# Linear-attention branch: normaliser carried as extra columns of V and the state, with regrouped output matmuls, PSUM banks and scaling

A Trainium2 kernel in raw Bass, reviewed for correctness before it was run.

## The reference

~~~python
import numpy as np
import jax
import jax.numpy as jnp
def _softmax(x, axis=-1):
    return jax.nn.softmax(x, axis=axis)
def _gelu(x):
    return jax.nn.gelu(x, approximate=True)
def _silu(x):
    return jax.nn.silu(x)
def _sigmoid(x):
    return jax.nn.sigmoid(x)
def _layernorm(x, axis=-1, eps=1e-05):
    m = jnp.mean(x, axis=axis, keepdims=True)
    v = jnp.var(x, axis=axis, keepdims=True)
    return (x - m) / jnp.sqrt(v + eps)
def _scatter_add(tgt, idx, src, axis=0):
    return tgt.at[idx].add(src)
def _segment_sum(src, seg, n):
    return jax.ops.segment_sum(src, seg, n)
kernel_name = 'mk_seq_preln_d1_jaxref_r8_412ad1'
def setup_inputs(seed: int=0):
    np.random.seed(seed)
    _w = jnp.asarray
    def _L0_attn_setup():
        import jax, jax.numpy as jnp
        import numpy as np
        HIDDEN = 256
        N_HEADS = 16
        HEAD_DIM = HIDDEN // N_HEADS
        def rotate_half(x):
            x1, x2 = jnp.split(x, 2, axis=-1)
            return jnp.concatenate([-x2, x1], axis=-1)
        key = jax.random.key(seed)
        k0, k1, k2, k3, k4 = jax.random.split(key, 5)
        B, S = (1, 256)
        scale = 1.0 / np.sqrt(HIDDEN)
        return {'hidden_states': jax.random.normal(k0, (B, S, HIDDEN), dtype=jnp.float32), 'Wq': jax.random.normal(k1, (HIDDEN, HIDDEN), dtype=jnp.float32) * scale, 'Wk': jax.random.normal(k2, (HIDDEN, HIDDEN), dtype=jnp.float32) * scale, 'Wv': jax.random.normal(k3, (HIDDEN, HIDDEN), dtype=jnp.float32) * scale, 'Wo': jax.random.normal(k4, (HIDDEN, HIDDEN), dtype=jnp.float32) * scale, 'gate': jnp.zeros((1, N_HEADS, 1, 1), dtype=jnp.float32)}
    _L0_attn_in = _L0_attn_setup()
    def _L0_ffn_setup():
        import jax, jax.numpy as jnp
        import numpy as np
        B, S, H, F, E, K = (2, 128, 256, 688, 8, 2)
        key = jax.random.key(seed)
        k0, k1, k2, k3, k4 = jax.random.split(key, 5)
        x = jax.random.normal(k0, (B, S, H), dtype=jnp.float32)
        router_w = jax.random.normal(k1, (E, H), dtype=jnp.float32) * 0.02
        gate_w = jax.random.normal(k2, (E, F, H), dtype=jnp.float32) * 0.02
        up_w = jax.random.normal(k3, (E, F, H), dtype=jnp.float32) * 0.02
        down_w = jax.random.normal(k4, (E, H, F), dtype=jnp.float32) * 0.02
        return {'x': x, 'router_w': router_w, 'gate_w': gate_w, 'up_w': up_w, 'down_w': down_w}
    _L0_ffn_in = _L0_ffn_setup()
    _d = {'L0_attn_hidden_states': _L0_attn_in['hidden_states'], 'L0_attn_Wq': _L0_attn_in['Wq'], 'L0_attn_Wk': _L0_attn_in['Wk'], 'L0_attn_Wv': _L0_attn_in['Wv'], 'L0_attn_Wo': _L0_attn_in['Wo'], 'L0_attn_gate': _L0_attn_in['gate'], 'L0_ffn_router_w': _L0_ffn_in['router_w'], 'L0_ffn_gate_w': _L0_ffn_in['gate_w'], 'L0_ffn_up_w': _L0_ffn_in['up_w'], 'L0_ffn_down_w': _L0_ffn_in['down_w']}
    _x0 = _d['L0_attn_hidden_states']
    _d['L0_attn_hidden_states'] = jax.random.normal(jax.random.fold_in(jax.random.key(seed), 1), (1, 1024, 256), dtype=_x0.dtype)
    del _x0
    return _d
def reference(L0_attn_hidden_states, L0_attn_Wq, L0_attn_Wk, L0_attn_Wv, L0_attn_Wo, L0_attn_gate, L0_ffn_router_w, L0_ffn_gate_w, L0_ffn_up_w, L0_ffn_down_w):
    def _L0_attn_ref(hidden_states, Wq, Wk, Wv, Wo, gate):
        import jax, jax.numpy as jnp
        import numpy as np
        HIDDEN = 256
        N_HEADS = 16
        HEAD_DIM = HIDDEN // N_HEADS
        def rotate_half(x):
            x1, x2 = jnp.split(x, 2, axis=-1)
            return jnp.concatenate([-x2, x1], axis=-1)
        B, S, H = hidden_states.shape
        q = hidden_states @ Wq.T
        k = hidden_states @ Wk.T
        v = hidden_states @ Wv.T
        inv_freq = 1.0 / 10000.0 ** (jnp.arange(0, H, 2, dtype=jnp.float32) / H)
        t = jnp.arange(S, dtype=jnp.float32)
        freqs = t[:, None] * inv_freq[None, :]
        emb = jnp.concatenate([freqs, freqs], axis=-1)[None]
        cos, sin = (jnp.cos(emb), jnp.sin(emb))
        q = q * cos + rotate_half(q) * sin
        k = k * cos + rotate_half(k) * sin
        def split_heads(x):
            return x.reshape(B, S, N_HEADS, HEAD_DIM).transpose(0, 2, 1, 3)
        q, k, v = (split_heads(q), split_heads(k), split_heads(v))
        k_feat = jax.nn.elu(k) + 1.0
        memory = jnp.einsum('bhsd,bhse->bhde', k_feat, v)
        norm_term = k_feat.sum(axis=2)
        q_feat = jax.nn.elu(q) + 1.0
        mem_out = jnp.einsum('bhsd,bhde->bhse', q_feat, memory)
        denom = jnp.einsum('bhsd,bhd->bhs', q_feat, norm_term)[..., None]
        mem_out = mem_out / denom
        scale = 1.0 / jnp.sqrt(jnp.float32(HEAD_DIM))
        scores = jnp.einsum('bhqd,bhkd->bhqk', q, k) * scale
        attn = jnp.einsum('bhqk,bhkd->bhqd', jax.nn.softmax(scores, axis=-1), v)
        g = jax.nn.sigmoid(gate)
        combined = g * mem_out + (1.0 - g) * attn
        combined = combined.transpose(0, 2, 1, 3).reshape(B, S, H)
        return combined @ Wo.T
    def _L0_ffn_ref(x, router_w, gate_w, up_w, down_w):
        import jax, jax.numpy as jnp
        import numpy as np
        B, S, H, F, E, K = (2, 128, 256, 688, 8, 2)
        b, s, h = x.shape
        xf = x.reshape(-1, h)
        logits = xf @ router_w.T
        top_v, top_i = jax.lax.top_k(logits, K)
        probs = jax.nn.softmax(top_v.astype(jnp.float32), axis=-1).astype(logits.dtype)
        combine = jnp.sum(jax.nn.one_hot(top_i, E, dtype=x.dtype) * probs[..., None], axis=1)
        g = jnp.einsum('th,efh->etf', xf, gate_w)
        u = jnp.einsum('th,efh->etf', xf, up_w)
        y = jnp.einsum('etf,ehf->eth', jax.nn.silu(g) * u, down_w)
        out = jnp.einsum('te,eth->th', combine, y)
        return out.reshape(b, s, h)
    x = L0_attn_hidden_states
    x = x + _L0_attn_ref(_layernorm(x, axis=-1), L0_attn_Wq, L0_attn_Wk, L0_attn_Wv, L0_attn_Wo, L0_attn_gate)
    x = x + _L0_ffn_ref(_layernorm(x, axis=-1), L0_ffn_router_w, L0_ffn_gate_w, L0_ffn_up_w, L0_ffn_down_w)
    return x
_drawn_inputs = setup_inputs
def setup_inputs(seed=0):
    import zlib
    import numpy as np
    out = dict(_drawn_inputs(seed))
    spreads = {'L0_attn_gate': (0.0, 0.8)}
    factors = {'L0_ffn_router_w': 3.276,
     'L0_ffn_gate_w': 2.879,
     'L0_ffn_up_w': 2.855,
     'L0_ffn_down_w': 2.86}
    for name, (base, spread) in spreads.items():
        noise = np.random.default_rng([zlib.crc32(name.encode()), seed]).standard_normal(out[name].shape)
        drawn = base * np.exp(spread * noise) if base else spread * noise
        out[name] = jnp.asarray(drawn.astype(out[name].dtype))
    for name, factor in factors.items():
        out[name] = (out[name] * factor).astype(out[name].dtype)
    return out
~~~

## The kernel before

This version passed the check below.

Parts that the change does not touch are left out, as marked.

~~~python
from contextlib import ExitStack
import concourse.bass as bass
from concourse import mybir
from concourse.alu_op_type import AluOpType as ALU
import numpy as np
ACT = mybir.ActivationFunctionType
F32, BF16, U32, I32 = mybir.dt.float32, mybir.dt.bfloat16, mybir.dt.uint32, mybir.dt.int32
AX = mybir.AxisListType
P = 128
T, H, NH = 1024, 256, 16
HD = H // NH
TT, HB = T // P, H // P
HALF = T // 2
E, F, K = 8, 688, 2
FB = [P, P, P, P, 88, 88]
FO = [sum(FB[:i]) for i in range(len(FB))]
FN = F // 2
NTILE = (K * T + E * (P - 1)) // P
PAIRS = (NTILE - 1) // 2
NSLOT = (E * T) + P
ROW = H + 2
EPS = 1e-5
NQ = NH // 4
UNITS = 2 * NQ
STEPS = 32
GROUPS = 6
QPART = [0, 0, 1, 1, 0, 2]
KPART = [0, 1, 0, 1, 2, 0]
SROWS = GROUPS * HD
LEAD = 44
PEEL = 11
C_ID, C_MASK, C_TRI, C_LTI, C_J, C_IOTA = 0, 128, 256, 384, 448, 512
C_EVEN = C_IOTA + E
C_ROW0 = C_EVEN + PAIRS
C_PAD = C_ROW0 + NTILE + 1
C_TOK = C_PAD + 1
C_LIST = C_TOK + TT
C_TAU = C_LIST + E
NCONST = C_TAU + (NTILE + 1) * E
def constants():
# ... lines 41 to 47 left out
    c[:, C_J:C_J + E * E] = np.tile(np.arange(T // P) * P, E)
# ... lines 49 to 58 left out
def block_kernel(nc, x_d, w_d, rope_d, const_d, gate_d, router_d, gu_d, dn_d, out_d):
    ctx = ExitStack()
    with ctx:
        WORDS = 53200
        mem = ctx.enter_context(nc.sbuf_tensor("mem", [P, WORDS], F32))
        psum = ctx.enter_context(nc.psum_tensor("psum", [P, 8, 512], F32))
# ... lines 65 to 74 left out
        G = 0
# ... lines 76 to 92 left out
        A = E * HB * 2 * F
        dn = words(A, len(FB), E, H)
        kst = words(A, NQ, 4, T, dt=BF16)
        qst = words(A + 8192, 4, 4, HALF, dt=BF16)
        prob = words(A + 12288, 8, HALF)
        resid = words(A + 12288, 2, HB, HALF)
        at = [A + 16384]
        def keep(*shape, dt=F32, parts=P):
            n = int(np.prod(shape))
            n = n if dt != BF16 else (n + 1) // 2
            v = words(at[0], *shape, dt=dt, parts=parts)
            at[0] += n
            return v
        x = keep(TT, H)
        b_v = at[0]
        v = keep(TT, H)
        vst = keep(2, TT, 4, 32)
        lin = keep(TT, H)
        b_end = at[0]
        comb = keep(4, H)
        wo = keep(HB, H)
        const = keep(NCONST)
        xn2 = keep(4, K, ROW)
        ident_b = keep(P, dt=BF16)
        state = keep(HB, P + 8)
        stat = keep(TT, 6)
        mv = keep(TT, 2)
        rstd = keep(TT)
        gate = keep(NH)
        gate_e = keep(NH)
        gate_1 = keep(NH)
        omg = keep(NH)
        half_c = keep(TT)
        ones8 = keep(8)
        lin_den = keep(TT, HB, 8)
        lin_r = keep(TT, HB, 8)
        den_r = keep(4, 4)
        den_g = keep(4, 4)
        mx = keep(2, 16)
        mhl = keep(2, 16, dt=BF16)
        mT = keep(P, dt=BF16, parts=32)
        router = keep(HB, E)
        lg = keep(4, E)
        top = keep(4, 8)
        topi = keep(4, 8, dt=U32)
        topf = keep(4, K)
        onehot = keep(K, 4, E)
        chosen = keep(TT, E, dt=BF16)
        tri_b = keep(P, dt=BF16)
        ones_b = keep(P, dt=BF16)
# ... lines 143 to 176 left out
        parts_d = nc.dram_tensor("parts_d", [2, 3, H, T], BF16).ap()
        xg_d = nc.dram_tensor("xg_d", [NSLOT, ROW], F32).ap()
        sum_d = nc.dram_tensor("sum_d", [T + P, H], F32).ap()
        def sem(name):
            return ctx.enter_context(nc.semaphore(name))
        x_in = [sem(f"x_in{i}") for i in range(4)]
        w_in = [sem(f"w_in{i}") for i in range(3)]
        rope_in, const_in, gate_in, wo_in, router_in = (sem(n) for n in
            ("rope_in", "const_in", "gate_in", "wo_in", "router_in"))
        ones_set, kst_set, xg_set, xg_filled = (sem(n) for n in ("ones_set", "kst_set", "xg_set", "xg_filled"))
        identb_ready = sem("identb_ready")
        dve_step = sem("dve_step")
        var_ready, rstd_ready, xn_ready, xnT_ps, xnT_ready = (sem(n) for n in
            ("var_ready", "rstd_ready", "xn_ready", "xnT_ps", "xnT_ready"))
        qk_ps, rope_mul, rope_ready = sem("qk_ps"), sem("rope_mul"), sem("rope_ready")
        hi_ready, res_ready, mid_ready, lo_ready = (sem(n) for n in ("hi_ready", "res_ready", "mid_ready", "lo_ready"))
        part_out = [sem(f"part_out{i}") for i in range(4)]
        v_ps, v_ready = sem("v_ps"), sem("v_ready")
        neg_ready, relu_ready, nexp_ready, feat_ready = (sem(n) for n in
            ("neg_ready", "relu_ready", "nexp_ready", "feat_ready"))
        kft_ps, kft_ready, st_ps, st_ready, lin_ps, lin_read, lin_ready = (sem(n) for n in
            ("kft_ps", "kft_ready", "st_ps", "st_ready", "lin_ps", "lin_read", "lin_ready"))
        gexp_ready, gate_ready = sem("gexp_ready"), sem("gate_ready")
        k_in, q_in = sem("k_in"), sem("q_in")
        k0_in = sem("k0_in")
        sc_ps, max_ready, mhl_ready, mT_ps, mT_ready, mrow_in = (sem(n) for n in
            ("sc_ps", "max_ready", "mhl_ready", "mT_ps", "mT_ready", "mrow_in"))
        sct_ps, exp_ready, av_ps, osb_ready, v_staged = (sem(n) for n in
            ("sct_ps", "exp_ready", "av_ps", "osb_ready", "v_staged"))
        oT_ps, oT_read, mix_ready = sem("oT_ps"), sem("oT_read"), sem("mix_ready")
        combT_ps, combT_ready, wo_ps, x2_ready, xn2_ready, row_ready, xn2T_ps, xn2T_ready = (sem(n) for n in
            ("combT_ps", "combT_ready", "wo_ps", "x2_ready", "xn2_ready", "row_ready", "xn2T_ps", "xn2T_ready"))
        lg_ps, lg_read, top_ready, pexp_ready, chosen_ready, rank_ps, slot_ready, expert_ready = (sem(n) for n in
            ("lg_ps", "lg_read", "top_ready", "pexp_ready", "chosen_ready", "rank_ps", "slot_ready", "expert_ready"))
        sum_init, scattered = sem("sum_init"), sem("scattered")
        gu_in, dn_in = sem("gu_in"), sem("dn_in")
        xg_in = [sem("xg_in0"), sem("xg_in1")]
        xgT_ps, xgT_ready, gu_ps, silu_ready, hid_ready = (sem(n) for n in
# ... lines 215 to 218 left out
        QK_IDX = [(0, 0), (0, 1), (1, 0), (1, 1)]
# ... lines 220 to 224 left out
        ALL = STEPS * UNITS
        def attention(eng, steps):
            for t in range(PEEL):
                steps(0, t)
            with eng.Fori(0, NQ // 2) as i:
                for t in range(PEEL, 2 * STEPS + PEEL):
                    steps(i, t)
            for t in range(PEEL, NQ * STEPS):
                steps(NQ // 2, t)
        def bank(hf, idx):
            return idx if hf else 7
        POST = {NQ * STEPS + n: w for n, w in {
            13: ("combT", 0), 14: ("copy", 0), 15: ("combT", 1), 16: ("copy", 1),
            18: ("wo", 0), 19: ("add", 0), 27: ("wo", 1), 28: ("add", 1), 31: ("norm", 0),
            STEPS + 12: ("xn2T", 2), STEPS + 13: ("copy", 2), STEPS + 14: ("xn2T", 3),
            STEPS + 15: ("copy", 3), STEPS + 17: ("logits", 0), STEPS + 18: ("choose", 0),
            STEPS + 20: ("top", 0), STEPS + 28: ("rank", 0), STEPS + 29: ("place", 0)}.items()}
        def place(i, t):
            return 2 * i + t // STEPS, t % STEPS, 2 * STEPS * i + t
        block = ctx.enter_context(nc.Block())
        @block.sync
        def _(sp):
            for i in range(4):
                sp.dma_start(x[:, 2 * i:2 * i + 2, :], x_v[:, 2 * i:2 * i + 2, :]).then_inc(x_in[i], 16)
                if i == 1:
                    sp.dma_start(const, const_d).then_inc(const_in, 16)
            sp.dma_start(wqkv[:, 1], w_d[:, 1]).then_inc(w_in[1], 16)
            sp.dma_start(wo, w_d[:, 3]).then_inc(wo_in, 16)
            sp.dma_start(router, router_d).then_inc(router_in, 16)
            def parts_out(i):
                w, hf = QK_IDX[i]
                for s, ready in enumerate((hi_ready, mid_ready, lo_ready)):
                    sp.wait_ge(ready, i + 1)
                    sp.dma_start(pv[w, s][:, :, cols(hf)], parts[:, w, s, :, cols(hf)]).then_inc(part_out[i], 16)
            def k_stack(qd, done):
                for g in range(GROUPS):
                    src = parts_d[0, KPART[g]].rearrange("(q j r) t -> q r j t", j=4, r=HD)[qd]
                    sp.dma_start(kst[g * HD:(g + 1) * HD, qd], src).then_inc(done, 16)
            def q_stack(qd, hf, sl):
                for g in range(GROUPS):
                    src = parts_d[1, QPART[g]].rearrange("(q j r) t -> q r j t", j=4, r=HD)[qd]
                    sp.dma_start(qst[g * HD:(g + 1) * HD, sl], src[:, :, cols(hf)]).then_inc(q_in, 16)
            def max_rows(u, sl):
                sp.wait_ge(mT_ready, u + 1)
                for s in range(2):
                    dst = qst[SROWS + s:SROWS + s + 1, sl].rearrange("p j q -> p (j q)")
# ... lines 271 to 278 left out
            for qd in range(1, NQ):
                k_stack(qd, k_in)
                sp.wait_ge(k_in, 16 * GROUPS * qd)
                sp.wait_ge(q_in, 16 * GROUPS * qd)
                q_stack(qd, 0, qd)
            parts_out(3)
# ... lines 285 to 298 left out
            sp.dma_start(sum_d[T:], x[:, 0]).then_inc(sum_init, 16)
            sp.wait_ge(scattered, 16 * K * TT)
            sp.wait_ge(expert_ready, 2)
            def load_xg(t, par):
# ... lines 303 to 311 left out
                        sp.wait_ge(xgT_ready, t)
                        load_xg(t + 1, (r + 1) % 2)
            sp.wait_ge(y_added, 32 * pairs + 16)
            sp.dma_start(out_d.rearrange("o (p n) h -> p (o n h)", p=P),
                         sum_d[0:T].rearrange("(p n) h -> p (n h)", p=P)).then_inc(out_done, 16)
            sp.wait_ge(out_done, 16)
        @block.gpsimd
        def _(pool):
            pool.memset(half_c, -0.5).then_inc(ones_set, 1)
            pool.memset(ones8, 1.0).then_inc(ones_set, 1)
            pool.memset(vst.rearrange("p a n j c -> p (a n j c)"), 1.0).then_inc(ones_set, 1)
            pool.wait_ge(ones_set, 3)
            def reciprocal_root(c, n):
                pool.wait_ge(var_ready, n)
                nc.gpsimd.tensor_tensor(rstd[:, c], rstd[:, c], half_c[:, c], ALU.pow).then_inc(rstd_ready, 1)
            for g in range(4):
                reciprocal_root(slice(2 * g, 2 * g + 2), g + 1)
            for i, (w, hf) in enumerate(QK_IDX):
                o, c = (kT, qT)[w], cols(hf)
                pool.wait_ge(rope_mul, i + 1)
                nc.gpsimd.tensor_tensor(o[:, 0, c], tmp[:, 0], tmp[:, 1], ALU.subtract)
                nc.gpsimd.tensor_tensor(o[:, 1, c], tmp[:, 2], tmp[:, 3], ALU.add).then_inc(rope_ready, 1)
            tv = tmp.rearrange("p (b h) c -> p b (h c)", b=HB)
            for i, dst in enumerate((kfeat, qfeat)):
                pool.wait_ge(relu_ready, i + 1)
                pool.wait_ge(nexp_ready, i + 1)
                if i == 1:
                    pool.wait_ge(v_ps, 4)
                nc.gpsimd.tensor_tensor(dst, relu, tv, ALU.add).then_inc(feat_ready, 1)
            def stage_v(u, sl, qd):
                src = v.rearrange("p n (q c) -> p q n c", q=NQ)[:, qd].rearrange("p n (j c) -> p n j c", c=HD)
                nc.gpsimd.tensor_copy(vst[:, sl, :, :, 0:HD], src).then_inc(v_staged, 1)
            pool.wait_ge(v_ready, 4)
            stage_v(0, 0, 0)
            stage_v(1, 1, 1)
            pool.wait_ge(xg_set, 1)
            pool.wait_ge(lin_ps, 5)
            for i in range(4):
                pool.wait_ge(part_out[i], 48)
            def fill(lo, hi):
                pool.dma_start(xg_d[lo:hi].rearrange("(n p) h -> p n h", p=P),
                               xn2[:, 0, 0:1].to_broadcast([P, (hi - lo) // P, ROW])).then_inc(xg_filled, 16)
            for e in range(E):
                for m in range(2):
                    pool.wait_ge(av_ps, 4 * (e - e % 2) + 2 * (e % 2) + m + 1)
                    if m == 0:
                        fill(e * T, (e + 1) * T)
                    elif e < E - 1:
                        pool.dma_start(gu[:, e], gu_d[:, e]).then_inc(gu_in, 16)
                    else:
                        fill(E * T, NSLOT)
                if e in (2, 4, 6):
                    u = e // 2 + 1
                    stage_v(u, u % 2, u % NQ)
            pool.wait_ge(av_ps, 8 * NQ)
            stage_v(NQ + 1, (NQ + 1) % 2, 1)
            def scatter(hf):
# ... lines 369 to 402 left out
        def _(act):
            act.dma_start(wqkv[:, 0], w_d[:, 0]).then_inc(w_in[0], 16)
            act.dma_start(rope, rope_d).then_inc(rope_in, 16)
            act.dma_start(gate, gate_d.to_broadcast([P, NH])).then_inc(gate_in, 16)
            act.dma_start(wqkv[:, 2], w_d[:, 2]).then_inc(w_in[2], 16)
            act.wait_ge(gate_in, 16)
            nc.scalar.activation(gate_e, gate, ACT.Exp, scale=-1.0).then_inc(gexp_ready, 1)
            for hf in range(2):
                for b in range(HB):
                    act.wait_ge(xnT_ps, 2 * hf + b + 1)
                    nc.scalar.copy(xnT[:, b, cols(hf)], psum[:, 2 * hf + b]).then_inc(xnT_ready, 1)
            for i, (w, hf) in enumerate(QK_IDX):
                act.wait_ge(rope_ready, i + 1)
                nc.scalar.copy(parts[:, w, 0, :, cols(hf)], (kT, qT)[w][:, :, cols(hf)]).then_inc(hi_ready, 1)
                if i == 2:
                    act.wait_ge(v_ps, 2)
                    for j in range(2):
                        nc.scalar.copy(v[:, 2 * j:2 * j + 2], psum[:, j].rearrange("p (n c) -> p n c", n=2)).then_inc(v_ready, 1)
                act.wait_ge(res_ready, i + 1)
                nc.scalar.copy(parts[:, w, 1, :, cols(hf)], resid[:, i % 2]).then_inc(mid_ready, 1)
                if i == 2:
                    act.wait_ge(v_ps, 4)
                    for j in range(2, 4):
                        nc.scalar.copy(v[:, 2 * j:2 * j + 2], psum[:, j].rearrange("p (n c) -> p n c", n=2)).then_inc(v_ready, 1)
            for i in range(2):
                act.wait_ge(rope_mul, 4) if i == 0 else act.wait_ge(feat_ready, 1)
                nc.scalar.activation(relu, (kT, qT)[i], ACT.Relu).then_inc(relu_ready, 1)
                act.wait_ge(neg_ready, i + 1)
                nc.scalar.activation(tmp, tmp, ACT.Exp).then_inc(nexp_ready, 1)
            for i in range(4):
                b, g = i // 2, i % 2
                act.wait_ge(kft_ps, i + 1)
                nc.scalar.copy(kfeat_tok[:, 4 * g:4 * g + 4, b * P:(b + 1) * P],
                               psum[:, 4 + i].rearrange("p (n c) -> p n c", n=4)).then_inc(kft_ready, 1)
            def turned_copy(hf, n):
                if n < 2:
                    act.wait_ge(combT_ps, 2 * hf + n + 1)
                    nc.scalar.copy(combT[:, n], psum[:, bank(hf, n)]).then_inc(combT_ready, 1)
                else:
                    act.wait_ge(xn2T_ps, 2 * hf + n - 1)
                    nc.scalar.copy(xn2T[:, n - 2], psum[:, bank(hf, n + 2)]).then_inc(xn2T_ready, 1)
            def second_exp(hf):
                act.wait_ge(top_ready, hf + 1)
                nc.scalar.activation(pw_e, pw_d, ACT.Exp).then_inc(pexp_ready, 1)
            def osb_copy(u, par):
                act.wait_ge(av_ps, 8 * u + 8)
                nc.scalar.copy(osb[:, par], psum[:, 6]).then_inc(osb_ready, 1)
            def steps(i, t):
                u, r, n = place(i, t)
# ... lines 452 to 454 left out
                nc.scalar.activation(prob[:, t % 8], psum[:, 4 + t % 2], ACT.Exp,
                                     scale=HD ** -0.5).then_inc(exp_ready, 1)
                if r == 3 and t > 3:
                    osb_copy(u - 1, (t // STEPS - 1) % 2)
# ... lines 459 to 492 left out
        def _(dve):
            V = nc.vector
            chain = [0]
            def link(ins):
                chain[0] += 1
                ins.then_inc(dve_step, 1)
# ... lines 499 to 507 left out
            def normalise(i):
                dve.wait_ge(rstd_ready, i + 1)
                for n in (2 * i, 2 * i + 1):
                    V.tensor_scalar(xn[:, n], x[:, n], mv[:, n, 0:1], rstd[:, n:n + 1],
                                    ALU.subtract, ALU.mult).then_inc(xn_ready, 1)
            two = float(np.array(0xBF80BF80, np.uint32).view(np.float32))
            V.memset(mem[SROWS:SROWS + 2, A:A + 2 * NQ * T], two).then_inc(kst_set, 1)
            for i in range(4):
                dve.wait_ge(x_in[i], 16)
# ... lines 517 to 520 left out
            dve.wait_ge(const_in, 16)
            V.tensor_copy(ident_b, ident).then_inc(identb_ready, 1)
            V.tensor_copy(tri_b, const[:, C_TRI:C_TRI + P])
            V.memset(ones_b, 1.0)
            V.memset(xn2[:, 0, 0, 0:H + 1], 0.0)
            V.tensor_copy(xn2[:, 0, 0, H + 1:ROW].bitcast(U32), const[:, C_PAD:C_PAD + 1]).then_inc(xg_set, 1)
            dve.wait_ge(gexp_ready, 1)
            link(V.tensor_scalar(gate_1, gate_e, 1.0, None, ALU.add))
            link(V.reciprocal(gate, gate_1))
            link(V.tensor_tensor(omg, gate, gate_e, ALU.mult))
            dve.wait_ge(rope_in, 16)
            def split(i):
                w, hf = QK_IDX[i]
                dve.wait_ge(hi_ready, i + 1)
                V.tensor_tensor(resid[:, i % 2], (kT, qT)[w][:, :, cols(hf)], parts[:, w, 0, :, cols(hf)],
                                ALU.subtract).then_inc(res_ready, 1)
                dve.wait_ge(mid_ready, i + 1)
                V.tensor_tensor(parts[:, w, 2, :, cols(hf)], resid[:, i % 2], parts[:, w, 1, :, cols(hf)],
                                ALU.subtract).then_inc(lo_ready, 1)
            for i, (w, hf) in enumerate(QK_IDX):
                c, b = cols(hf), 4 + 2 * (i % 2)
                dve.wait_ge(qk_ps, i + 1)
# ... lines 543 to 546 left out
                V.tensor_tensor(tmp[:, 2], psum[:, b + 1], rope[:, 0, c], ALU.mult)
                V.tensor_tensor(tmp[:, 3], psum[:, b], rope[:, 1, c], ALU.mult).then_inc(rope_mul, 1)
                if i:
                    split(i - 1)
# ... lines 551 to 564 left out
            def max_turned(u):
                dve.wait_ge(mT_ps, u + 1)
                dve.wait_ge(mrow_in, 32 * u)
                V.tensor_copy(mT, psum[0:32, 7, 0:P // 2].bitcast(BF16)).then_inc(mT_ready, 1)
            tv = tmp.rearrange("p (b h) c -> p b (h c)", b=HB)
            def minimum(i):
                dve.wait_ge(rope_ready, 4)
                if i == 1:
                    dve.wait_ge(feat_ready, 1)
                V.tensor_scalar(tv, (kT, qT)[i], 0.0, None, ALU.min).then_inc(neg_ready, 1)
            def mask_state():
                dve.wait_ge(st_ps, 4)
                for b in range(HB):
                    V.tensor_tensor(state[:, b, 0:P], psum[:, 4, b * P:(b + 1) * P],
                                    const[:, C_MASK:C_MASK + P], ALU.mult)
                    ins = V.tensor_tensor(state[:, b, P:], psum[:, 5, b * 8:(b + 1) * 8],
                                          const[:, C_MASK:C_MASK + P:HD], ALU.mult)
                ins.then_inc(st_ready, 1)
            def lin_norm():
                dve.wait_ge(lin_ps, 1)
                V.tensor_copy(lin_den.rearrange("p n b h -> p (n b h)"), psum[:, 7, 0:TT * NH]).then_inc(lin_read, 1)
                dve.wait_ge(lin_read, 1)
                link(V.reciprocal(lin_r, lin_den))
                link(V.tensor_tensor(lin_den, lin_r, gate.rearrange("p (b h) -> p b h", b=HB).unsqueeze(1)
                                     .to_broadcast([P, TT, HB, 8]), ALU.mult))
            def lin_scale(j):
                dve.wait_ge(lin_ps, j + 2)
                by = lin_den[:, 2 * j:2 * j + 2].rearrange("p n b h -> p (n b h)")
                V.tensor_tensor(lin[:, 2 * j:2 * j + 2].rearrange("p n (h c) -> p (n h) c", c=HD),
                                psum[:, 4 + j].rearrange("p (h c) -> p h c", c=HD),
                                by.unsqueeze(2).to_broadcast([P, 2 * NH, HD]), ALU.mult).then_inc(lin_ready, 1)
            minimum(0)
            for s in range(LEAD):
                score_side(0, s)
                if s == 7:
                    minimum(1)
                if s == 37:
                    mask_state()
            lin_norm()
            for j in range(3):
                lin_scale(j)
            def mix(u, qd, hf):
                o = psum[:, 7].rearrange("p (b j c) -> p b j c", b=4, j=4)
                dve.wait_ge(oT_ps, u + 1)
                V.reciprocal(den_r, o[:, :, :, HD]).then_inc(oT_read, 1)
                dve.wait_ge(oT_read, 4 * u + 1)
                om = omg.rearrange("p (q j) -> p q j", q=NQ)[:, qd]
                V.tensor_tensor(den_g, den_r, om.unsqueeze(1).to_broadcast([P, 4, 4]), ALU.mult).then_inc(oT_read, 1)
                dve.wait_ge(oT_read, 4 * u + 2)
                dst = comb.rearrange("p n (q c) -> p q n c", q=NQ)[:, qd]
                V.tensor_tensor(dst.rearrange("p n (j c) -> p n j c", c=HD), o[:, :, :, 0:HD],
                                den_g.unsqueeze(3).to_broadcast([P, 4, 4, HD]), ALU.mult).then_inc(oT_read, 1)
                dve.wait_ge(oT_read, 4 * u + 3)
                src = lin[:, 4 * hf:4 * hf + 4].rearrange("p n (q c) -> p q n c", q=NQ)[:, qd]
                V.tensor_tensor(dst, dst, src, ALU.add).then_inc(oT_read, 1)
            def add_x(hf, n):
                dve.wait_ge(wo_ps, 2 * hf + n + 1)
# ... lines 622 to 625 left out
            def second_norm(hf):
# ... lines 627 to 631 left out
                for n in range(4):
                    m = 4 * hf + n
                    for k in range(K):
                        V.tensor_scalar(xn2[:, n, k, 0:H], x[:, m], mv[:, m, 0:1], rstd[:, m:m + 1],
                                        ALU.subtract, ALU.mult).then_inc(xn2_ready, 1)
            def choose(hf):
                dve.wait_ge(lg_ps, hf + 1)
# ... lines 639 to 653 left out
            def place_rows(hf):
                dve.wait_ge(pexp_ready, hf + 1)
                link(V.tensor_scalar(pw_s, pw_e, 1.0, None, ALU.add))
                link(V.reciprocal(xn2[:, :, 0, H], pw_s))
                V.tensor_tensor(xn2[:, :, 1, H], xn2[:, :, 0, H], pw_e, ALU.mult)
                for k in range(K):
                    V.tensor_copy(xn2[:, :, k, H + 1].bitcast(U32), const[:, C_TOK + 4 * hf:C_TOK + 4 * hf + 4])
                dve.wait_ge(rank_ps, hf + 1)
                link(V.tensor_tensor(pos, psum[:, bank(hf, 7), 0:4 * E].rearrange("p (n e) -> p n e", e=E),
                                     const[:, C_LIST:C_LIST + E].unsqueeze(1).to_broadcast([P, 4, E]), ALU.add))
                for k in range(K):
                    ins = V.tensor_tensor(sel[:, k], onehot[:, k], pos, ALU.mult)
                link(ins)
                link(V.tensor_reduce(slot_f, sel, AX.X, ALU.add))
                V.tensor_copy(slot[:, hf], slot_f).then_inc(slot_ready, 1)
            def steps(i, t):
                u, r, n = place(i, t)
                if t == 4:
                    lin_scale(3)
                if not (isinstance(n, int) and n + LEAD >= ALL):
                    score_side(i, t + LEAD)
                elif n + LEAD == ALL + 5:
                    max_turned(UNITS - 1)
                if r == 10 and t > 10:
                    unit = u - 1
                    mix(unit, (u + 3) % NQ, 0 if not isinstance(n, int) or unit < NQ else 1)
                if isinstance(n, int) and n in POST:
                    f, k = POST[n]
# ... lines 682 to 713 left out
            link(V.tensor_reduce(ex_n, tau_n, AX.X, ALU.add))
            V.tensor_scalar(ex_i, ex_f, float(E - 1), None, ALU.min).then_inc(expert_ready, 1)
            link(V.scalar_tensor_tensor(out=ex_r, in0=ex_n, scalar=-float(P), in1=const[:, C_ROW0:C_ROW0 + NTILE + 1],
                                        op0=ALU.mult, op1=ALU.add))
            link(V.scalar_tensor_tensor(out=ex_n, in0=ex_f, scalar=float(T), in1=ex_r, op0=ALU.mult, op1=ALU.add))
            V.tensor_scalar(row_i, ex_n, float(E * T), None, ALU.min).then_inc(expert_ready, 1)
            def xgT_copy(t, par):
                dve.wait_ge(xgT_ps, t + 1)
                V.tensor_copy(meta[:, par], xg[:, par, H:ROW].bitcast(U32))
                V.tensor_copy(xgT[:, par], psum[:, 7, 0:HB * P].rearrange("p (b c) -> p b c", b=HB)).then_inc(xgT_ready, 1)
            def hidden(t, par):
                dve.wait_ge(silu_ready, t + 1)
                V.tensor_tensor(hid[:, par].rearrange("p (b c) -> p b c", b=2),
                                act_g[:, par].rearrange("p (b c) -> p b c", b=2),
                                psum[:, 2:4, 0:FN], ALU.mult).then_inc(hid_ready, 1)
            def hidT_copy(t, par):
                dve.wait_ge(hidT_ps, t + 1)
# ... lines 731 to 752 left out
        def _(pe):
            def mm(*a, **k):
                return nc.tensor.matmul(*a, **k)
            pe.wait_ge(const_in, 16)
# ... lines 757 to 774 left out
            pe.wait_ge(xnT_ready, 4)
            for n in range(TT):
                for b in range(HB):
                    ins = mm(psum[:, n // 2, (n % 2) * H:(n % 2 + 1) * H], xnT[:, b, n * P:(n + 1) * P],
                             wqkv[:, 2, b], start=(b == 0), stop=(b == HB - 1))
                if n % 2:
                    ins.then_inc(v_ps, 1)
            def lin_turn(b, g):
                pe.wait_ge(feat_ready, 1)
                pe.wait_ge(rope_mul, 4)
                for n in range(4):
                    ins = nc.tensor.transpose(psum[:, 4 + 2 * b + g, n * P:(n + 1) * P],
                                              kfeat[:, b, (4 * g + n) * P:(4 * g + n + 1) * P], ident)
                ins.then_inc(kft_ps, 1)
            def lin_state(b, k):
                pe.wait_ge(kft_ready, 2 * b + 2)
                pe.wait_ge(ones_set, 2)
                for n in range(TT):
                    o, rhs = ((psum[:, 4, b * P:(b + 1) * P], v[:, n, b * P:(b + 1) * P]) if k == 0 else
                              (psum[:, 5, b * 8:(b + 1) * 8], ones8))
                    ins = mm(o, kfeat_tok[:, n, b * P:(b + 1) * P], rhs, start=(n == 0), stop=(n == TT - 1))
                ins.then_inc(st_ps, 1)
            def lin_norms():
                pe.wait_ge(feat_ready, 2)
                pe.wait_ge(st_ready, 1)
                pe.wait_ge(mT_ready, 1)
                for n in range(TT):
                    for b in range(HB):
                        ins = mm(psum[:, 7, (HB * n + b) * 8:(HB * n + b + 1) * 8],
                                 qfeat[:, b, n * P:(n + 1) * P], state[:, b, P:], start=True, stop=True)
                ins.then_inc(lin_ps, 1)
            def lin_out(j):
                if j == 3:
                    pe.wait_ge(lin_read, 1)
                for n in range(2):
                    for b in range(HB):
                        ins = mm(psum[:, 4 + j, (HB * n + b) * P:(HB * n + b + 1) * P],
                                 qfeat[:, b, (2 * j + n) * P:(2 * j + n + 1) * P], state[:, b, 0:P],
                                 start=True, stop=True)
                ins.then_inc(lin_ps, 1)
            def score(i, t):
                u, s, _ = place(i, t)
                k, kh = s // 2, s % 2
                j, qb = k // 4, k % 4
                pair = STEPS * i + t // 2
                if s == 0:
                    pe.wait_ge(q_in, 16 * GROUPS * (u + 1))
                if kh == 0 and t >= 4:
                    pe.wait_ge(max_ready, pair - 1)
                ins = mm(psum[:, 2 * (k % 2) + kh], qst[0:SROWS, u % 4, j, qb * P:(qb + 1) * P],
                         kst[0:SROWS, u % NQ, j, cols(kh)], start=True, stop=True)
                if kh:
                    ins.then_inc(sc_ps, 1)
# ... lines 828 to 831 left out
            def score_t(i, t):
# ... lines 833 to 838 left out
                mm(psum[:, 4 + t % 2], kst[0:SROWS + 2, u % NQ, j, kb * P:(kb + 1) * P],
                   qst[0:SROWS + 2, u % 4, j], start=True, stop=True).then_inc(sct_ps, 1)
            def product(i, g):
                u, kb = 2 * i + g // 8, g % 8
# ... lines 843 to 851 left out
            def turn_o(u, par):
                pe.wait_ge(osb_ready, u + 1)
                pe.wait_ge(mT_ready, u + 2 if not isinstance(u, int) else min(u + 2, UNITS))
                if isinstance(u, int) and u == NQ:
                    pe.wait_ge(x2_ready, 2)
# ... lines 857 to 861 left out
            def post(hf, f, k):
# ... lines 863 to 870 left out
                if f == "wo":
                    pe.wait_ge(combT_ready, 2 * hf + 2)
                    pe.wait_ge(wo_in, 16)
                    if k and not hf:
                        pe.wait_ge(mT_ready, NQ + 2)
                    for n in range(2):
                        for b in range(HB):
# ... lines 878 to 881 left out
                if f == "xn2T":
                    b = k - 2
                    pe.wait_ge(xn2_ready, 8 * (hf + 1))
                    if not hf:
                        pe.wait_ge(xn2T_ready, 1) if b else pe.wait_ge(oT_read, 4 * (NQ + 1))
                    for n in range(4):
                        ins = nc.tensor.transpose(psum[:, bank(hf, 4 + b), n * P:(n + 1) * P],
# ... lines 889 to 898 left out
                if f == "rank":
                    if not hf:
                        pe.wait_ge(mT_ready, NQ + 3)
                    pe.wait_ge(chosen_ready, hf + 1)
                    o = psum[:, bank(hf, 7), 0:4 * E]
# ... lines 904 to 910 left out
                    if hf:
                        for n in range(TT):
                            ins = mm(psum[:, 5, 0:E], ones_b, chosen[:, n], start=(n == 0), stop=(n == TT - 1))
                    ins.then_inc(rank_ps, 1)
            pe.wait_ge(kst_set, 1)
            pe.wait_ge(identb_ready, 1)
            pe.wait_ge(v_ready, 4)
            pe.wait_ge(k0_in, 16 * GROUPS)
            for s in range(LEAD):
                score(0, s)
                if s in (20, 22, 24, 26):
                    lin_turn((s - 20) // 4, (s - 20) // 2 % 2)
                if s in (28, 30, 32, 34):
                    lin_state((s - 28) // 4, (s - 28) // 2 % 2)
                if s == 36:
                    pe.wait_ge(kft_ready, 4)
                    turn_max(0)
                if s == 40:
                    lin_norms()
                if s > 40:
                    lin_out(s - 41)
            pe.wait_ge(lin_ready, 2)
            pe.wait_ge(ones_set, 3)
            def steps(i, t):
                u, r, n = place(i, t)
                score_t(i, t)
                if not (isinstance(n, int) and n + LEAD >= ALL):
                    score(i, t + LEAD)
                if t == 3:
                    lin_out(3)
                    pe.wait_ge(lin_ready, 3)
                if t % 4 == 1 and t > 1:
                    product(i, t // 4 - 1)
                if r == 8 and t > 8:
                    turn_o(u - 1, (t // STEPS - 1) % 2)
                if (t + LEAD) % STEPS == 3:
                    m = 2 * i + (t + LEAD) // STEPS - 1
                    if not (isinstance(n, int) and n + LEAD > ALL + 3):
                        pe.wait_ge(oT_read, 4 * (m - 1))
                        pe.wait_ge(lin_ready, 4)
                        if isinstance(m, int) and m == NQ + 1:
                            pe.wait_ge(x2_ready, 1)
                        if isinstance(m, int) and m == NQ + 2:
                            pe.wait_ge(lg_read, 1)
                        turn_max(m)
                if isinstance(n, int) and n in POST:
                    post(0, *POST[n])
            attention(pe, steps)
            product(NQ // 2, NQ * STEPS // 4 - 1)
            pe.wait_ge(oT_read, 4 * (UNITS - 1))
            turn_o(UNITS - 1, 1)
# ... lines 962 to 1000 left out
            turn_hidden(0, 0)
            pe.wait_ge(dn_in, 16 * len(FB))
            with pe.Fori(0, PAIRS) as i:
                with pe.If_lt(pe.to_reg(i), pairs):
# ... lines 1005 to 1011 left out
def kernel(**inputs):
# ... lines 1013 to 1031 left out
    args = [nc.dram_tensor(n, a.shape, mybir.dt.from_np(a.dtype), kind="ExternalInput").ap()
            for n, a in arrays.items()]
    args.append(nc.dram_tensor("out", [1, T, H], F32, kind="ExternalOutput").ap())
# ... lines 1035 to 1037 left out
~~~

## The change

The denominator of the linear-attention branch no longer has its own matmuls. Each 128-wide block of `v` gains eight columns of ones, so the state matmul yields the memory and the key sum together, and one matmul per (token tile, feature block) yields the numerator and its eight denominators side by side. The sixteen output blocks of 136 columns go three to a PSUM bank, in six groups over banks 4 to 7. DVE takes the reciprocal, applies the gate and scales each group, with the last two groups issued in the first steps of the attention pipeline.

~~~diff
--- before.py
+++ after.py
@@ -104,9 +104,9 @@
             at[0] += n
             return v
         x = keep(TT, H)
         b_v = at[0]
-        v = keep(TT, H)
+        v = keep(TT, HB, P + 8)
         vst = keep(2, TT, 4, 32)
         lin = keep(TT, H)
         b_end = at[0]
         comb = keep(4, H)
@@ -122,11 +122,11 @@
         gate_e = keep(NH)
         gate_1 = keep(NH)
         omg = keep(NH)
         half_c = keep(TT)
-        ones8 = keep(8)
-        lin_den = keep(TT, HB, 8)
-        lin_r = keep(TT, HB, 8)
+        gate_2 = keep(2, NH)
+        lin_r = keep(3, 8)
+        lin_g = keep(3, 8)
         den_r = keep(4, 4)
         den_g = keep(4, 4)
         mx = keep(2, 16)
         mhl = keep(2, 16, dt=BF16)
@@ -193,10 +193,10 @@
         part_out = [sem(f"part_out{i}") for i in range(4)]
         v_ps, v_ready = sem("v_ps"), sem("v_ready")
         neg_ready, relu_ready, nexp_ready, feat_ready = (sem(n) for n in
             ("neg_ready", "relu_ready", "nexp_ready", "feat_ready"))
-        kft_ps, kft_ready, st_ps, st_ready, lin_ps, lin_read, lin_ready = (sem(n) for n in
-            ("kft_ps", "kft_ready", "st_ps", "st_ready", "lin_ps", "lin_read", "lin_ready"))
+        kft_ps, kft_ready, st_ps, st_ready, lin_ps, lin_ready = (sem(n) for n in
+            ("kft_ps", "kft_ready", "st_ps", "st_ready", "lin_ps", "lin_ready"))
         gexp_ready, gate_ready = sem("gexp_ready"), sem("gate_ready")
         k_in, q_in = sem("k_in"), sem("q_in")
         k0_in = sem("k0_in")
         sc_ps, max_ready, mhl_ready, mT_ps, mT_ready, mrow_in = (sem(n) for n in
@@ -230,8 +230,11 @@
                 for t in range(PEEL, 2 * STEPS + PEEL):
                     steps(i, t)
             for t in range(PEEL, NQ * STEPS):
                 steps(NQ // 2, t)
+        LW = P + 8
+        LIN = [list(range(g, min(g + 3, HB * TT))) for g in range(0, HB * TT, 3)]
+        LIN_BANK = [4, 5, 6, 7, 6, 7]
         def bank(hf, idx):
             return idx if hf else 7
         POST = {NQ * STEPS + n: w for n, w in {
             13: ("combT", 0), 14: ("copy", 0), 15: ("combT", 1), 16: ("copy", 1),
@@ -317,9 +320,9 @@
             sp.wait_ge(out_done, 16)
         @block.gpsimd
         def _(pool):
             pool.memset(half_c, -0.5).then_inc(ones_set, 1)
-            pool.memset(ones8, 1.0).then_inc(ones_set, 1)
+            pool.memset(v[:, :, :, P:].rearrange("p n b c -> p (n b) c"), 1.0).then_inc(ones_set, 1)
             pool.memset(vst.rearrange("p a n j c -> p (a n j c)"), 1.0).then_inc(ones_set, 1)
             pool.wait_ge(ones_set, 3)
             def reciprocal_root(c, n):
                 pool.wait_ge(var_ready, n)
@@ -338,15 +341,16 @@
                 if i == 1:
                     pool.wait_ge(v_ps, 4)
                 nc.gpsimd.tensor_tensor(dst, relu, tv, ALU.add).then_inc(feat_ready, 1)
             def stage_v(u, sl, qd):
-                src = v.rearrange("p n (q c) -> p q n c", q=NQ)[:, qd].rearrange("p n (j c) -> p n j c", c=HD)
+                c = qd % 2 * 4 * HD
+                src = v[:, :, qd // 2, c:c + 4 * HD].rearrange("p n (j c) -> p n j c", c=HD)
                 nc.gpsimd.tensor_copy(vst[:, sl, :, :, 0:HD], src).then_inc(v_staged, 1)
             pool.wait_ge(v_ready, 4)
             stage_v(0, 0, 0)
             stage_v(1, 1, 1)
             pool.wait_ge(xg_set, 1)
-            pool.wait_ge(lin_ps, 5)
+            pool.wait_ge(lin_ps, len(LIN))
             for i in range(4):
                 pool.wait_ge(part_out[i], 48)
             def fill(lo, hi):
                 pool.dma_start(xg_d[lo:hi].rearrange("(n p) h -> p n h", p=P),
@@ -416,15 +420,17 @@
                 nc.scalar.copy(parts[:, w, 0, :, cols(hf)], (kT, qT)[w][:, :, cols(hf)]).then_inc(hi_ready, 1)
                 if i == 2:
                     act.wait_ge(v_ps, 2)
                     for j in range(2):
-                        nc.scalar.copy(v[:, 2 * j:2 * j + 2], psum[:, j].rearrange("p (n c) -> p n c", n=2)).then_inc(v_ready, 1)
+                        nc.scalar.copy(v[:, 2 * j:2 * j + 2, :, 0:P],
+                                       psum[:, j].rearrange("p (n b c) -> p n b c", n=2, b=HB)).then_inc(v_ready, 1)
                 act.wait_ge(res_ready, i + 1)
                 nc.scalar.copy(parts[:, w, 1, :, cols(hf)], resid[:, i % 2]).then_inc(mid_ready, 1)
                 if i == 2:
                     act.wait_ge(v_ps, 4)
                     for j in range(2, 4):
-                        nc.scalar.copy(v[:, 2 * j:2 * j + 2], psum[:, j].rearrange("p (n c) -> p n c", n=2)).then_inc(v_ready, 1)
+                        nc.scalar.copy(v[:, 2 * j:2 * j + 2, :, 0:P],
+                                       psum[:, j].rearrange("p (n b c) -> p n b c", n=2, b=HB)).then_inc(v_ready, 1)
             for i in range(2):
                 act.wait_ge(rope_mul, 4) if i == 0 else act.wait_ge(feat_ready, 1)
                 nc.scalar.activation(relu, (kT, qT)[i], ACT.Relu).then_inc(relu_ready, 1)
                 act.wait_ge(neg_ready, i + 1)
@@ -526,8 +532,10 @@
             V.tensor_copy(xn2[:, 0, 0, H + 1:ROW].bitcast(U32), const[:, C_PAD:C_PAD + 1]).then_inc(xg_set, 1)
             dve.wait_ge(gexp_ready, 1)
             link(V.tensor_scalar(gate_1, gate_e, 1.0, None, ALU.add))
             link(V.reciprocal(gate, gate_1))
+            for k in range(2):
+                V.tensor_copy(gate_2[:, k], gate)
             link(V.tensor_tensor(omg, gate, gate_e, ALU.mult))
             dve.wait_ge(rope_in, 16)
             def split(i):
                 w, hf = QK_IDX[i]
@@ -572,38 +580,35 @@
                 if i == 1:
                     dve.wait_ge(feat_ready, 1)
                 V.tensor_scalar(tv, (kT, qT)[i], 0.0, None, ALU.min).then_inc(neg_ready, 1)
             def mask_state():
-                dve.wait_ge(st_ps, 4)
-                for b in range(HB):
-                    V.tensor_tensor(state[:, b, 0:P], psum[:, 4, b * P:(b + 1) * P],
-                                    const[:, C_MASK:C_MASK + P], ALU.mult)
-                    ins = V.tensor_tensor(state[:, b, P:], psum[:, 5, b * 8:(b + 1) * 8],
-                                          const[:, C_MASK:C_MASK + P:HD], ALU.mult)
-                ins.then_inc(st_ready, 1)
-            def lin_norm():
-                dve.wait_ge(lin_ps, 1)
-                V.tensor_copy(lin_den.rearrange("p n b h -> p (n b h)"), psum[:, 7, 0:TT * NH]).then_inc(lin_read, 1)
-                dve.wait_ge(lin_read, 1)
-                link(V.reciprocal(lin_r, lin_den))
-                link(V.tensor_tensor(lin_den, lin_r, gate.rearrange("p (b h) -> p b h", b=HB).unsqueeze(1)
-                                     .to_broadcast([P, TT, HB, 8]), ALU.mult))
+                dve.wait_ge(st_ps, 2)
+                src = psum[:, 4, 0:HB * LW].rearrange("p (b c) -> p b c", b=HB)
+                mask = const[:, C_MASK:C_MASK + P]
+                V.tensor_tensor(state[:, :, 0:P], src[:, :, 0:P], mask.unsqueeze(1).to_broadcast([P, HB, P]), ALU.mult)
+                V.tensor_tensor(state[:, :, P:], src[:, :, P:], mask[:, 0:P:HD].unsqueeze(1).to_broadcast([P, HB, 8]),
+                                ALU.mult).then_inc(st_ready, 1)
             def lin_scale(j):
-                dve.wait_ge(lin_ps, j + 2)
-                by = lin_den[:, 2 * j:2 * j + 2].rearrange("p n b h -> p (n b h)")
-                V.tensor_tensor(lin[:, 2 * j:2 * j + 2].rearrange("p n (h c) -> p (n h) c", c=HD),
-                                psum[:, 4 + j].rearrange("p (h c) -> p h c", c=HD),
-                                by.unsqueeze(2).to_broadcast([P, 2 * NH, HD]), ALU.mult).then_inc(lin_ready, 1)
+                g0, m = LIN[j][0], len(LIN[j])
+                dve.wait_ge(lin_ps, j + 1)
+                src = psum[:, LIN_BANK[j], 0:m * LW].rearrange("p (g c) -> p g c", g=m)
+                link(V.reciprocal(lin_r[:, 0:m], src[:, :, P:]))
+                g = gate_2.rearrange("p a (b h) -> p (a b) h", h=8)[:, g0 % HB:g0 % HB + m]
+                link(V.tensor_tensor(lin_g[:, 0:m], lin_r[:, 0:m], g, ALU.mult))
+                V.tensor_tensor(lin.rearrange("p n (b h c) -> p (n b) h c", b=HB, c=HD)[:, g0:g0 + m],
+                                src[:, :, 0:P].rearrange("p g (h c) -> p g h c", c=HD),
+                                lin_g[:, 0:m].unsqueeze(3).to_broadcast([P, m, 8, HD]), ALU.mult).then_inc(lin_ready, 1)
             minimum(0)
             for s in range(LEAD):
                 score_side(0, s)
                 if s == 7:
                     minimum(1)
-                if s == 37:
+                if s == 35:
                     mask_state()
-            lin_norm()
-            for j in range(3):
-                lin_scale(j)
+                if s in (41, 43):
+                    lin_scale(s // 2 - 20)
+            lin_scale(2)
+            lin_scale(3)
             def mix(u, qd, hf):
                 o = psum[:, 7].rearrange("p (b j c) -> p b j c", b=4, j=4)
                 dve.wait_ge(oT_ps, u + 1)
                 V.reciprocal(den_r, o[:, :, :, HD]).then_inc(oT_read, 1)
@@ -667,10 +672,10 @@
                 link(V.tensor_reduce(slot_f, sel, AX.X, ALU.add))
                 V.tensor_copy(slot[:, hf], slot_f).then_inc(slot_ready, 1)
             def steps(i, t):
                 u, r, n = place(i, t)
-                if t == 4:
-                    lin_scale(3)
+                if t in (2, 4):
+                    lin_scale(3 + t // 2)
                 if not (isinstance(n, int) and n + LEAD >= ALL):
                     score_side(i, t + LEAD)
                 elif n + LEAD == ALL + 5:
                     max_turned(UNITS - 1)
@@ -785,33 +790,27 @@
                 for n in range(4):
                     ins = nc.tensor.transpose(psum[:, 4 + 2 * b + g, n * P:(n + 1) * P],
                                               kfeat[:, b, (4 * g + n) * P:(4 * g + n + 1) * P], ident)
                 ins.then_inc(kft_ps, 1)
-            def lin_state(b, k):
+            def lin_state(b):
                 pe.wait_ge(kft_ready, 2 * b + 2)
                 pe.wait_ge(ones_set, 2)
                 for n in range(TT):
-                    o, rhs = ((psum[:, 4, b * P:(b + 1) * P], v[:, n, b * P:(b + 1) * P]) if k == 0 else
-                              (psum[:, 5, b * 8:(b + 1) * 8], ones8))
-                    ins = mm(o, kfeat_tok[:, n, b * P:(b + 1) * P], rhs, start=(n == 0), stop=(n == TT - 1))
+                    ins = mm(psum[:, 4, b * LW:(b + 1) * LW], kfeat_tok[:, n, b * P:(b + 1) * P], v[:, n, b],
+                             start=(n == 0), stop=(n == TT - 1))
                 ins.then_inc(st_ps, 1)
-            def lin_norms():
-                pe.wait_ge(feat_ready, 2)
-                pe.wait_ge(st_ready, 1)
-                pe.wait_ge(mT_ready, 1)
-                for n in range(TT):
-                    for b in range(HB):
-                        ins = mm(psum[:, 7, (HB * n + b) * 8:(HB * n + b + 1) * 8],
-                                 qfeat[:, b, n * P:(n + 1) * P], state[:, b, P:], start=True, stop=True)
-                ins.then_inc(lin_ps, 1)
             def lin_out(j):
+                if j == 0:
+                    pe.wait_ge(feat_ready, 2)
+                    pe.wait_ge(st_ready, 1)
                 if j == 3:
-                    pe.wait_ge(lin_read, 1)
-                for n in range(2):
-                    for b in range(HB):
-                        ins = mm(psum[:, 4 + j, (HB * n + b) * P:(HB * n + b + 1) * P],
-                                 qfeat[:, b, (2 * j + n) * P:(2 * j + n + 1) * P], state[:, b, 0:P],
-                                 start=True, stop=True)
+                    pe.wait_ge(mT_ready, 1)
+                if j > 3:
+                    pe.wait_ge(lin_ready, j - 1)
+                for k, g in enumerate(LIN[j]):
+                    n, b = g // HB, g % HB
+                    ins = mm(psum[:, LIN_BANK[j], k * LW:(k + 1) * LW], qfeat[:, b, n * P:(n + 1) * P],
+                             state[:, b], start=True, stop=True)
                 ins.then_inc(lin_ps, 1)
             def score(i, t):
                 u, s, _ = place(i, t)
                 k, kh = s // 2, s % 2
@@ -919,36 +918,35 @@
             for s in range(LEAD):
                 score(0, s)
                 if s in (20, 22, 24, 26):
                     lin_turn((s - 20) // 4, (s - 20) // 2 % 2)
-                if s in (28, 30, 32, 34):
-                    lin_state((s - 28) // 4, (s - 28) // 2 % 2)
+                if s in (28, 32):
+                    lin_state((s - 28) // 4)
                 if s == 36:
                     pe.wait_ge(kft_ready, 4)
                     turn_max(0)
-                if s == 40:
-                    lin_norms()
-                if s > 40:
-                    lin_out(s - 41)
+                if s in (38, 39, 40, 42):
+                    lin_out((38, 39, 40, 42).index(s))
             pe.wait_ge(lin_ready, 2)
             pe.wait_ge(ones_set, 3)
             def steps(i, t):
                 u, r, n = place(i, t)
                 score_t(i, t)
                 if not (isinstance(n, int) and n + LEAD >= ALL):
                     score(i, t + LEAD)
-                if t == 3:
-                    lin_out(3)
-                    pe.wait_ge(lin_ready, 3)
+                if t in (1, 3):
+                    lin_out(4 + t // 2)
+                if t == 4:
+                    pe.wait_ge(lin_ready, 5)
                 if t % 4 == 1 and t > 1:
                     product(i, t // 4 - 1)
                 if r == 8 and t > 8:
                     turn_o(u - 1, (t // STEPS - 1) % 2)
                 if (t + LEAD) % STEPS == 3:
                     m = 2 * i + (t + LEAD) // STEPS - 1
                     if not (isinstance(n, int) and n + LEAD > ALL + 3):
                         pe.wait_ge(oT_read, 4 * (m - 1))
-                        pe.wait_ge(lin_ready, 4)
+                        pe.wait_ge(lin_ready, 6)
                         if isinstance(m, int) and m == NQ + 1:
                             pe.wait_ge(x2_ready, 1)
                         if isinstance(m, int) and m == NQ + 2:
                             pe.wait_ge(lg_read, 1)
~~~

## The check

The check is the build for the chip, then a run in the instruction-level simulator with its race detector on. The run must end, and the outputs must be finite and agree with the reference within bounds. The ways it can end:

A. it passes
B. a data race: two accesses to the same memory (SBUF, PSUM or DRAM) that nothing orders, a PSUM bank conflict among them
C. a semaphore race: a wait that different increments can meet, or an increment or clear that is not ordered with a wait and can change what the wait sees
D. deadlock or hang: instructions wait on each other for ever, whether the build finds the cycle, the simulator stops, or the run times out
E. NaN or inf turns up in an output or on the way
F. wrong values: finite, but they differ from the reference by more than the check allows
G. a read of memory that was never written or still holds another tile's data, or an access out of bounds
H. the build refuses the kernel: no space, an operand or instruction that the hardware rules do not allow, or a check of the builder such as low-precision accumulation
I. the chip stops the program with an error

## The review, before the run

**PSUM banks, the riskiest part.** `LIN_BANK = [4, 5, 6, 7, 6, 7]`.
- Bank 4: both `lin_state` calls write columns 0:272. The second waits `kft_ready` 4. Group b=0 has finished accumulating before group b=1's `start` clears the bank's written bits, so nothing is lost (the Trainium skill, "PSUM — Partial Sum Buffer": the clear affects bits, not data). `mask_state` reads after `st_ps` 2, and `lin_out(0)` writes after `st_ready` 1.
- Banks 5 and 6: their earlier readers are the ACT copies, covered by the `kft_ready` 4 that PE awaited at s=32.
- Bank 7: `turn_max(0)` writes at s=36 and `max_turned(0)` reads. `lin_out(3)` at s=42 waits `mT_ready` 1.
- Reuse: `lin_out(4)` needs `lin_ready` 3 (`lin_scale(2)` has left bank 6). `lin_out(5)` needs `lin_ready` 4 (`lin_scale(3)` has left bank 7).
- Handover to attention: `score_t` takes banks 4 and 5 after `lin_ready` 2. `product` first writes bank 6 at t=5, after the `lin_ready` 5 wait at t=4. `turn_max(1)` writes bank 7 at t=23 after `lin_ready` 6.

**Counts.** `LIN` has six groups: 0-2, 3-5, 6-8, 9-11, 12-14 and 15. `lin_ps` and `lin_ready` each reach 6. `st_ps` reaches 2. Pool's wait is `len(LIN)` = 6, so `gu` loads stay behind the last `qfeat` read. The calls at t=1..4 lie in the peel (t<11) and run once; the loop body starts at t=11. `link` with its Python counter therefore stays outside `Fori`.

**Deadlock.** DVE at s=35 needs PE only to s=32. PE at s=38 needs DVE at s=35. DVE at s=41 and s=43 needs `lin_out(0)` and `lin_out(1)`, from s=38 and s=39. `lin_scale(2)` and `lin_scale(3)` follow the lead with `lin_ps` already bound for 4. PE at t=4 needs `lin_scale(4)`, which DVE runs at its t=2 and which waits on PE's t=1. `lin_scale(5)` at DVE's t=4 waits on PE's t=3. No cycle.

**The ones in `v`.** Pool's second memset fills `v[:, :, :, P:]`; PE waits `ones_set` 2 and `v_ready` 4. ACT writes only `0:P`, and only after `rope_ready`, which Pool raises after `ones_set` 3. The two writes are disjoint and also ordered.

**Indices.** `stage_v` maps qd to block `qd // 2` and column `qd % 2 * 64`, equal to the old column `qd * 64`. Group index g = 2n+b matches the `(n b)` merge of `lin` (steps 256 and 128). `gate_2` viewed as four blocks of 8, sliced from `g0 % HB`, needs at most index 3. The case m=1 keeps its unit dimension. Widths of 408 and 272 fit one 512-word bank. The largest DVE pattern has three free dimensions, like the one already in `mix`.

**DVE hazards.** The `gate_2` copies follow a linked reciprocal and precede the linked `omg`. `lin_r` and `lin_g` are linked before use. Rewriting `lin_g` follows the next group's linked reciprocal, which completes after the earlier read. `mix` reads `lin` after `oT_ps`, which PE raises only after its `lin_ready` 6 wait.

**Space.** `v` grows by 128 words and `gate_2` adds 32. `ones8` goes (8), and `lin_r` and `lin_g` take 48 words where `lin_r` and `lin_den` took 256. The net is 56 words fewer.

**Numerics.** Key sums and denominators use the same masks and fp32 products as before. The denominators are sums of products of elu+1, hence positive.

**Least trust.** The views over `b_v`..`b_end` are not shown. `vst` and `lin` move up by 128 words inside that range, and the ones must survive until `lin_state`. If the views are for the expert phase, which fits their size, the larger `v` still leaves them over data that dies earlier. A hard-coded offset or an early buffer there would break this.

A 87%, B 4%, C 1%, D 2%, E 1%, F 2%, G 1%, H 2%, I 0%.

Forecast: A.

## The result

The version passed the check.

## Which parts matter

Each of these was run through the same check:

- the change without its part at lines 348 to 426 (from `pool.wait_ge(lin_ps, 5)`) of the kernel before: was refused by the build ("AssertionError: tensor_copy free size mismatch: AP[0] has 544 elements per partition, AP[1] has 512 elements per partition /   line 1031, in kernel: block_kernel(nc, *args) /   line 406, in block_kernel: @block.scalar")

## Why

**Columns of ones in `v`.** Each block of `v` is now 136 wide, and two writers fill disjoint parts. Pool's `pool.memset(v[:, :, :, P:]...` writes the ones, and the ACT copies write `v[:, 2 * j:2 * j + 2, :, 0:P]`. Pool raises `rope_ready` only after `pool.wait_ge(ones_set, 3)`, and ACT waits for `rope_ready` before it copies. PE therefore finds the ones written once it has passed `pe.wait_ge(v_ready, 4)`.

The run with a part left out decides this place. With the old ACT copies the destination holds 2 × 2 × 136 = 544 elements per partition against 512 in PSUM, and the build refuses the size mismatch. That part also holds the change from `pool.wait_ge(lin_ps, 5)` to `len(LIN)`, but the refusal came first, so the run says nothing about that wait. It may not be needed for order: Pool's first fill also waits `av_ps` 1, and PE's first `product` (t=5) follows `lin_out(5)` (t=3). Not run.

**State in bank 4.** Both `lin_state` groups write `psum[:, 4, b * LW:(b + 1) * LW]`, columns 0:136 and 136:272. The first group has stopped before the second starts, so the second `start` meets no open sum. `mask_state` reads after `st_ps` 2, which counts the two groups. A leftover wait for 4 would never be met, because only two increments remain (not run).

**Reuse of banks 6 and 7.** `LIN_BANK = [4, 5, 6, 7, 6, 7]` gives each of these banks two groups.
- `pe.wait_ge(lin_ready, j - 1)` makes `lin_out(4)` wait for 3, so `lin_scale(2)` has finished with bank 6.
- It makes `lin_out(5)` wait for 4, so `lin_scale(3)` has finished with bank 7.
- A bound one lower would let PE write a bank that DVE may still be reading (not run).

**Handover to attention.** `score_t` writes banks 4 and 5 after `lin_ready` 2, and groups 0 and 1 sit in exactly those banks. `if t == 4: pe.wait_ge(lin_ready, 5)` stands before the first `product` at t=5. `turn_max(1)`, at t=23 since 23 + 44 = 67 and 67 % 32 = 3, follows `lin_ready` 6. The old final count of 4 would no longer cover `lin_scale(5)`, which reads bank 7. The `max_ready` waits in `score` probably order that read before t=23 all the same, since DVE runs `lin_scale(5)` at its t=4 (not run; `score_side` is left out).

**No cycle in the lead.** `mask_state` at DVE s=35 comes before `lin_out(0)` at PE s=38, and the loop of `score` and `score_side` calls keeps the engines in step. Placing `mask_state` after `score_side(0, 39)` would probably hang. PE would wait in `lin_out(0)` before issuing score 39, while DVE would wait for that score before `st_ready` (not run; the body of `score_side` is left out).

In the steps, `lin_out(4)` and `lin_out(5)` stand at PE t=1 and t=3. `lin_scale(4)` and `lin_scale(5)` stand at DVE t=2 and t=4. All lie below `PEEL` = 11, so they run once, outside `Fori`.

**Groups and gates.** Output block g is 2n + b, so a group starting at an odd g begins with block b=1. `gate_2` repeats the sixteen gates, and the slice from `g0 % HB` picks the matching blocks. Starting every slice at block 0 would exchange the two gate halves for groups 1, 3 and 5 (not run).

**Not settled.** The views over `b_v` to `b_end`, the end of `link`, and `score_side` are left out. The pass shows they agree with the new sizes; it does not show which line does so.

## On a chip

A simulator pass shows neither a gain in time nor freedom from hazards the simulator does not model. The VectorE page of the Trainium skill measures stale reads when one DVE instruction reads what the one just before it wrote with no semaphore. `lin_r` and `lin_g` depend here on a wait that `link` presumably holds in the lines left out, and no chip run is shown.

## The review in hindsight

The forecast was right. It was decided by tying each second use of banks 6 and 7 to a count: `lin_out(4)` to `lin_ready` 3, `lin_out(5)` to `lin_ready` 4, then 5 before `product` and 6 before `turn_max(1)`. The line "ACT writes only `0:P`" names the place that the run with a part left out shows to be necessary, though the 544 against 512 elements were not counted.

One reason was looser than the result. "DVE at s=35 needs PE only to s=32" holds for `mask_state` alone; `score_side(0, 35)` comes first in that trip and presumably needs PE's score at s=35. The conclusion stands, since 35 is still before 38. The line "so `gu` loads stay behind the last `qfeat` read" is right; the `av_ps` waits follow `lin_out(5)` in PE order as well.

The place given least trust, the views over `b_v` to `b_end`, caused no failure.

## What to carry to other kernels

When a buffer's rows are widened to carry extra columns, revisit every writer and reader that took the whole row: here the old copies became 544 elements against 512 and the build refused them. When work is regrouped so that PSUM banks are used more than once, list for each bank its users in order and match every reuse to the semaphore count of the reader before it. A run that the build refuses settles only the line it stops at, not the other lines left out with it.
